# A change to a kernel

A Trainium2 kernel in raw Bass. Each change is traced through the code before it is run; then its result is given, and at the end why.

## The inputs

From the reference program:

~~~python
kernel_name = 'mk_adaln_d1_jaxref_r8_19fe72'
~~~

The reference program's inputs, by name, type and shape:

~~~text
L0_attn_x: float32 [8, 512, 256]
L0_attn_Wq: float32 [2048, 256]
L0_attn_Wk: float32 [512, 256]
L0_attn_Wv: float32 [512, 256]
L0_attn_Wo: float32 [256, 2048]
L0_ffn_gate_w: float32 [15, 256]
L0_ffn_w1: float32 [15, 176, 256]
L0_ffn_w2: float32 [15, 256, 176]
L0_ffn_w3: float32 [15, 176, 256]
L0_ffn_sw1: float32 [176, 256]
L0_ffn_sw2: float32 [256, 176]
L0_ffn_sw3: float32 [176, 256]
L0_c: float32 [8, 256]
L0_wmod: float32 [256, 1536]
~~~

## The kernel

This version passes the check below. Parts that the changes do not touch are left out, as marked.

~~~python
import math
from contextlib import ExitStack
import concourse.bass as bass
from concourse import mybir
def adaln_moe_kernel(nc, x, c_t, wmod, wqkv_t, wo_t, gate_t, w13_t, w2_t, rope, tabc, tokc, out):
    fp32, f16, bf16, u32 = mybir.dt.float32, mybir.dt.float16, mybir.dt.bfloat16, mybir.dt.uint32
    ALU, ACT, AX = mybir.AluOpType, mybir.ActivationFunctionType, mybir.AxisListType
    B, S, D = x.shape
    TT = S // 128
    KK = D // 128
    HD = 128
    NKV = 4
    NH = 16
    GRP = NH // NKV
    NQK = NKV + NH
    NPROJ = (NQK + NKV) * HD
    VAT = NQK * HD
    E = gate_t.shape[1]
# ... lines 19 to 32 left out
    WSCALE = 16.0
    PSCALE = 1024.0
    SCALE = 1.0 / math.sqrt(HD)
    EPS = 1e-5
    NEG = -1e30
    PW = 1280
# ... lines 39 to 41 left out
    with ctx:
        def sb(name, shape, dt, stack=ctx):
            return stack.enter_context(nc.sbuf_tensor(name, shape, dt))
        def sem(name):
            return ctx.enter_context(nc.semaphore(name))
        xs = sb("xs", [128, B * TT, D], fp32)
# ... lines 48 to 53 left out
        wqkv_hi = sb("wqkv_hi", [128, KK, NPROJ], f16, p1)
        wqkv_lo = sb("wqkv_lo", [128, KK, NPROJ], f16, p1)
        ropes = sb("ropes", [128, 2, S], fp32, p1)
# ... lines 57 to 60 left out
        v_hi = sb("v_hi", [128, TT, NKV * HD], f16, p1)
        v_lo = sb("v_lo", [128, TT, NKV * HD], f16, p1)
        pr = sb("pr", [128, GRP, PW], fp32, p1)
        pt_hi = sb("pt_hi", [128, 2, PW], f16, p1)
        pt_lo = sb("pt_lo", [128, 2, PW], f16, p1)
        qk_hi = sb("qk_hi", [128, NQK, S], f16, p1)
        qk_lo = sb("qk_lo", [128, NQK, S], f16, p1)
        wo_hi = sb("wo_hi", [128, NH, D], f16, p1)
        wo_lo = sb("wo_lo", [128, NH, D], f16, p1)
        hT_hi = sb("hT_hi", [128, KK, S], f16, p1)
        hT_lo = sb("hT_lo", [128, KK, S], f16, p1)
        gate_f = sb("gate_f", [128, KK, E], fp32, p1)
        gate_hi = sb("gate_hi", [128, KK, E], f16, p1)
# ... lines 74 to 133 left out
        aT_lo = sb("aT_lo", [HI, 2, 2, 128], f16, p2)
        tcb, zrow = small[:, 0:512], small[:, 512:512 + W]
        sg = small[:, 800:800 + 2 * INTER].rearrange("p (a b) -> p a b", b=INTER)
        hh = small[:, 1152:1152 + 2 * INTER].rearrange("p (a b) -> p a b", b=INTER)
        p2.close()
        p3 = ExitStack()
# ... lines 140 to 161 stand in the diff
        c_exp, silu_step = sem("c_exp"), sem("silu_step")
        mod_product, mod_step = sem("mod_product"), sem("mod_step")
        mod_stored, rows_a_loaded = sem("mod_stored"), sem("rows_a_loaded")
        rows_b_loaded = sem("rows_b_loaded")
        stats_taken, mean_var = sem("stats_taken"), sem("mean_var")
        var_eps, rstd_set = sem("var_eps"), sem("rstd_set")
# ... lines 168 to 183 left out
        probs_transposed, probs_t_hi = sem("probs_transposed"), sem("probs_t_hi")
# ... lines 185 to 219 left out
        choices_added, sum_gated = sem("choices_added"), sem("sum_gated")
        output_ready = sem("output_ready")
        output_stored = sem("output_stored")
        SLOTS = 2
        PTB = 3
# ... lines 225 to 232 stand in the diff
              for h in (1, 0) for k in range(KK)]
        P2 += [(w2_hi[:, m, h * 2048:(h + 1) * 2048], w2_lo[:, m, h * 2048:(h + 1) * 2048], HI, 2048)
               for h in (1, 0) for m in range(2)]
        STAGE_OF = [0, 1, 0, 1, 2, 1, 2, 2]
        STAGED = [16, 16, 32, 48, 16, 32, 32, 48]
# ... lines 238 to 263 left out
        for n in range(6, NQK):
# ... lines 265 to 267 left out
        Q_POS = {n: q for q, (n, m) in enumerate(UNITS) if m is None}
        V_POS = {m: q for q, (n, m) in enumerate(UNITS) if m is not None}
# ... lines 270 to 297 left out
        def carrier():
            nc.vector.tensor_copy(carry[:, 0:1], ident[:, 0:1])
        def pool_carrier(k=1):
            return nc.gpsimd.tensor_tensor(carry[:, k:k + 1], ident[:, 0:1], ident[:, 1:2], ALU.add)
        @block.sync
# ... lines 303 to 328 stand in the diff
                sp.wait_ge(rope_products, N + 1)
                if N >= RSLOTS:
                    sp.wait_ge(qk_rotated, N - RSLOTS + 1)
                sp.dma_start(rt2[0:64, r, :], turn[64:128, r, :]).then_inc(swapped[r], 16)
                sp.dma_start(rt2[64:128, r, :], turn[0:64, r, :]).then_inc(swapped[r], 16)
            sp.wait_ge(ln1_done, TT)
            mod_rows(ra, 1, 0, 2, rows_a_loaded)
            for n in range(NKV):
# ... lines 337 to 344 stand in the diff
                    mod_rows(rb, b, 2, 3, rows_b_loaded)
                    sp.dma_start(hsh[:, (b - 1) * TT:b * TT, :], hm_b[:, :, 0:D]).then_inc(shared_rows_stored, 16)
                if b + 1 < B:
                    sp.wait_ge(ln1_done, (b + 2) * TT)
                    if b + 2 < B:
                        mod_rows(ra, b + 2, 0, 2, rows_a_loaded)
                    for n in range(NKV):
# ... lines 352 to 363 left out
            sp.wait_ge(qk_lo_set, B * NQK)
# ... lines 365 to 374 left out
            for r in range(UNR):
                load_shared(r)
                if r in (2, UNR - 1):
                    of = slice(0, 2) if r == 2 else slice(2, B)
                    sp.dma_start(gates[:, of, :], mscr[of, 5 * D:6 * D].unsqueeze(0).to_broadcast(
# ... lines 380 to 414 left out
        def _(pool):
# ... lines 416 to 433 left out
            def inverse_std(n):
                pool.wait_ge(mean_var, n + 1)
                nc.gpsimd.tensor_tensor(vare[:, :], mv[:, :, 1], cst[:, 0, :], ALU.add).then_inc(var_eps, 1)
                pool.wait_ge(var_eps, n + 1)
                nc.gpsimd.tensor_tensor(rstd[:, :], vare[:, :], cst[:, 1, :], ALU.pow).then_inc(rstd_set, 1)
# ... lines 439 to 443 left out
            def x_add(b, m):
                pool.wait_ge(out_gated, b + 1)
                at = slice(b * TT + 2 * m, b * TT + 2 * m + 2)
                nc.gpsimd.tensor_tensor(xs[:, at, :], xs[:, at, :], xn[:, 2 * m:2 * m + 2, :],
                                        ALU.add).then_inc(x_updated, 1)
            def modulate(b, m):
                tiles = (2 * m, 2 * m + 1)
                for i in tiles:
                    pool.wait_ge(xn_set, b * TT + i + 1)
                    pool.wait_ge(rows_b_loaded, b * 16 + 16)
                    nc.gpsimd.tensor_tensor(hc[:, i, :], xn[:, i, :], rows_b[:, 2, :], ALU.mult).then_inc(ln2_scaled, 1)
                for i in tiles:
                    pool.wait_ge(ln2_scaled, b * TT + i + 1)
                    pool.wait_ge(shared_rows_stored, b * 16 + 16)
                    nc.gpsimd.tensor_tensor(hm_b[:, i, 0:D], hc[:, i, :], rows_b[:, 1, :], ALU.add).then_inc(ln2_done, 1)
            def rope_sum(b, n):
                r = n % RSLOTS
                pool.wait_ge(swapped[r], ((b * NQK + n) // RSLOTS + 1) * 32)
                nc.gpsimd.tensor_tensor(rt1[:, r, :], rt1[:, r, :], rt2[:, r, :], ALU.subtract).then_inc(qk_rotated, 1)
            def normalise(b, h):
                slot = h % GRP
                for q, i in enumerate(STRIPS):
                    w = 128 * (i + 1)
                    p = pr[:, slot, P_AT[i]:P_AT[i] + w]
# ... lines 468 to 483 left out
            def project_phase(b):
                if b > 1:
                    begin_scatter(b - 2)
                for n in range(NKV - 1 if b > 0 else 0, NQK):
# ... lines 488 to 490 left out
                    if n == 4 and b + 1 < B:
                        inverse_std(ln1_s(b + 1))
# ... lines 493 to 501 left out
            def attention(b):
                for h in range(NH):
                    if h + AHEAD < NH:
                        normalise(b, h + AHEAD)
                    if b > 0:
                        if h == 0:
                            inverse_std(ln2_s(b - 1))
                            mean_shift(b - 1)
                        if h == 2 and b > 1:
                            end_scatter(b - 2)
                        if h in (2, 3):
                            modulate(b - 1, h - 2)
                    if b + 1 < B:
# ... lines 515 to 522 stand in the diff
            begin_scatter(B - 2)
            for j in range(2 * TT):
                scatter(j)
            end_scatter(B - 2)
            def down_lo(n):
                hi, lo, p, w = P2[n]
# ... lines 529 to 533 left out
            def shared_add(n):
                pool.wait_ge(result_evacuated, n + 1 + SLOTS)
                x_tile = xs[:, n:n + 1, :].squeeze(1)
                nc.gpsimd.tensor_tensor(x_tile, x_tile, ys[:, n % UNR, :], ALU.add).then_inc(shared_added, 1)
# ... lines 538 to 541 left out
            inverse_std(2 * B - 1)
# ... lines 543 to 563 left out
            for u in range(0, NRT // UNR):
                for r in range(UNR):
                    pool.wait_ge(result_evacuated, u * UNR + (NSH + r + 1 + SLOTS))
                    pool.wait_ge(send_begun, u * UNR + (r + 1))
                    pool_carrier().then_inc(send_begun, 1)
                    nc.gpsimd.indirect_dma_start(
                        out=yd[:, :], out_offset=bass.IndirectOffsetOnAxis(ap=goal[:, r:r + 1], axis=0),
                        in_=ys[:, r, :], in_offset=None, bounds_check=2 * T - 1,
# ... lines 572 to 589 stand in the diff
                               ps[:, rows_bank(n, m), :].rearrange("p (k t) -> p k t", k=KK)).then_inc(rows_t_hi, 1)
            def rot_hi(b, n):
                act.wait_ge(qk_rotated, b * NQK + n + 1)
                nc.scalar.copy(qk_hi[:, n, :], rt1[:, n % RSLOTS, :]).then_inc(qk_hi_set, 1)
            def values_hi(b, m):
                act.wait_ge(v_product, b * TT + (m + 1))
                nc.scalar.activation(v_hi[:, m, :], ps[:, value_bank(m), :], ACT.Copy,
                                     scale=1.0 / WSCALE).then_inc(v_hi_set, 1)
            def exps(b, h, strips=STRIPS):
                H, slot = b * NH + h, h % GRP
                for i in strips:
                    bank, col = S_BANK[i]
                    w = 128 * (i + 1)
                    act.wait_ge(max_ready, H * TT + M_READY[i])
                    nc.scalar.activation(pr[:, slot, P_AT[i]:P_AT[i] + w], ps[:, bank, col:col + w], ACT.Exp,
                                         bias=negm[:, slot, i:i + 1],
                                         accum_out=rsum[:, slot, i:i + 1]).then_inc(exp_done, 1)
            def transposed_p(b, h, parts=range(PTB)):
# ... lines 608 to 613 stand in the diff
                act.wait_ge(pv_product, b * NH + h + 1)
                nc.scalar.activation(qk_hi[:, NKV + h, :], ps[:, 6 + h % 2, :], ACT.Copy,
                                     scale=1.0 / PSCALE).then_inc(head_hi_set, 1)
            def normalise(b, i):
                act.wait_ge(rstd_set, ln2_s(b) + 1)
                act.wait_ge(shift_set, b + 1)
                nc.scalar.activation(xn[:, i, :], xs[:, b * TT + i, :], ACT.Identity, bias=shift[:, i:i + 1],
                                     scale=rstd[:, i:i + 1]).then_inc(xn_set, 1)
# ... lines 622 to 626 left out
            def project_phase(b):
                for n in range(NQK - 2):
# ... lines 629 to 634 left out
            def attention(b):
                for h in range(NH):
# ... lines 637 to 647 left out
                        transposed_p(b, h + 1, (2,))
                    head_hi(b, h)
                    if b > 0 and h in (1, 2):
                        normalise(b - 1, 2 * h - 2)
                        normalise(b - 1, 2 * h - 1)
                    if h in (1, 2):
# ... lines 654 to 659 stand in the diff
                hi, lo, p, w = P2[n]
                st = STAGE[STAGE_OF[n]][0:p, 0:w]
                act.wait_ge(piece_loaded[STAGE_OF[n]], STAGED[n])
                if n < 2 * KK:
                    nc.scalar.activation(hi, st, ACT.Copy, scale=WSCALE).then_inc(up_hi_set, 1)
                else:
# ... lines 666 to 673 stand in the diff
            for n in (4, 2, 5):
                weights_hi(n)
            def weights_hi_part(n, q):
                hi, lo, p, w = P2[n]
                c = slice(q * w // PARTS, (q + 1) * w // PARTS)
                st = STAGE[STAGE_OF[n]][0:p, c]
                act.wait_ge(piece_loaded[STAGE_OF[n]], STAGED[n])
                if n < 2 * KK:
                    nc.scalar.activation(hi[:, c], st, ACT.Copy, scale=WSCALE).then_inc(up_hi_set, 1)
                else:
                    nc.scalar.activation(st, st, ACT.Copy, scale=WSCALE).then_inc(piece_scaled, 1)
# ... lines 685 to 697 left out
            def tile_step(u, r, routed=None):
                for what, n, m, q, home in stages(u, r, routed):
# ... lines 700 to 702 left out
                    if what == "up":
                        act.wait_ge(up_product, n + 1)
                        nc.scalar.activation(sg[:, m % 2, :], ps[:, 2 + m % 2, 0:INTER], ACT.Silu,
                                             scale=1.0 / WSCALE).then_inc(silu_gate, 1)
# ... lines 707 to 715 left out
        def _(dve):
# ... lines 717 to 721 left out
            nc.vector.tensor_scalar(siluT[:, :, :], cE[:, :, :], 1.0, None, ALU.add).then_inc(silu_step, 1)
# ... lines 723 to 726 left out
            def statistics(n, t):
                carrier()
                for i in range(TT):
                    last = nc.vector.bn_stats(bst[:, i, :], xs[:, t + i, :])
# ... lines 731 to 736 left out
            def modulate_first(b, i):
                dve.wait_ge(mean_var, ln1_s(b) + 1)
                dve.wait_ge(rows_a_loaded, b * 16 + 16)
                if b > 2:
                    dve.wait_ge(ln2_scaled, (b - 2) * TT)
                nc.vector.scalar_tensor_tensor(xn[:, i, :], xs[:, b * TT + i, :], mv[:, i, 0:1], rows_a[:, 1, :],
                                               ALU.subtract, ALU.mult).then_inc(ln1_scaled, 1)
            def modulate_first_rest(b, i):
                dve.wait_ge(ln1_scaled, b * TT + i + 1)
                dve.wait_ge(rstd_set, ln1_s(b) + 1)
                nc.vector.scalar_tensor_tensor(hm_a[:, i, :], xn[:, i, :], rstd[:, i:i + 1], rows_a[:, 0, :],
                                               ALU.mult, ALU.add).then_inc(ln1_done, 1)
            def modulate_last(b, i):
                n = ln2_s(b)
                dve.wait_ge(mean_var, n + 1)
                nc.vector.scalar_tensor_tensor(xn[:, i, :], xs[:, b * TT + i, :], mv[:, i, 0:1], rows_b[:, 2, :],
                                               ALU.subtract, ALU.mult).then_inc(xn_set, 1)
                dve.wait_ge(rstd_set, n + 1)
                dve.wait_ge(shared_rows_stored, b * 16 + 16)
                dve.wait_ge(batch_sent, b + 1)
                dve.wait_ge(xn_set, b * TT + i + 1)
                nc.vector.scalar_tensor_tensor(hm_b[:, i, 0:D], xn[:, i, :], rstd[:, i:i + 1], rows_b[:, 1, :],
                                               ALU.mult, ALU.add).then_inc(ln2_done, 1)
# ... lines 760 to 799 stand in the diff
                t = slice(m * 256, (m + 1) * 256)
                nc.vector.tensor_tensor(hT_lo[:, :, t], ps[:, rows_bank(n, m), :].rearrange("p (k t) -> p k t", k=KK),
                                        hT_hi[:, :, t], ALU.subtract).then_inc(rows_t_lo, 1)
            def rot_products(b, n):
                N, r = b * NQK + n, n % RSLOTS
# ... lines 805 to 809 left out
                nc.vector.tensor_tensor(rot[:, r, :, :], ps[:, chunk_bank(n), :].unsqueeze(1).to_broadcast([128, 2, S]),
                                        ropes[:, :, :], ALU.mult).then_inc(rope_products, 1)
            def rot_lo(b, n):
                dve.wait_ge(qk_hi_set, b * NQK + n + 1)
                nc.vector.tensor_tensor(qk_lo[:, n, :], rt1[:, n % RSLOTS, :], qk_hi[:, n, :],
                                        ALU.subtract).then_inc(qk_lo_set, 1)
            def values_lo(b, m):
                dve.wait_ge(v_hi_set, b * TT + (m + 1))
                nc.vector.scalar_tensor_tensor(v_lo[:, m, :], ps[:, value_bank(m), :], 1.0 / WSCALE, v_hi[:, m, :],
# ... lines 819 to 829 left out
            def transposed_p(b, h, parts=range(PTB)):
                for n in parts:
                    bank, at, w = PT_EVAC[n]
                    dve.wait_ge(probs_t_hi, (b * NH + h) * PTB + (n + 1))
                    nc.vector.scalar_tensor_tensor(pt_lo[:, h % 2, at:at + w], ps[:, bank, 0:w], PSCALE,
                                                   pt_hi[:, h % 2, at:at + w], ALU.mult, ALU.subtract).then_inc(probs_t_lo, 1)
            def head_lo(b, h):
                dve.wait_ge(head_hi_set, b * NH + h + 1)
                nc.vector.scalar_tensor_tensor(qk_lo[:, NKV + h, :], ps[:, 6 + h % 2, :], 1.0 / PSCALE,
                                               qk_hi[:, NKV + h, :], ALU.mult, ALU.subtract).then_inc(head_lo_set, 1)
            def residual(b):
                dve.wait_ge(head_projected, b * NH + NH)
                dve.wait_ge(rows_b_loaded, b * 16 + 16)
                if b > 0:
                    dve.wait_ge(ln1_done, min(b + 2, B) * TT)
                nc.vector.scalar_tensor_tensor(xn[:, :, :], ps[:, O_BANK:O_BANK + 2, :].rearrange("p c (t d) -> p (c t) d", d=D),
                                               1.0 / WSCALE, rows_b[:, 0:1, :].to_broadcast([128, TT, D]),
                                               ALU.mult, ALU.mult).then_inc(out_gated, 1)
            def project_phase(b):
                for n in range(NKV - 1 if b > 0 else 0, NQK):
                    if n >= RSLOTS:
                        rot_lo(b, n - RSLOTS)
                    if n - 1 in V_AT:
                        values_lo(b, V_AT[n - 1])
# ... lines 854 to 859 stand in the diff
                                dve.wait_ge(x1_loaded, 16)
                            if b == 1:
                                dve.wait_ge(x_loaded, 16)
                            statistics(ln1_s(b + 1), (b + 1) * TT)
                        if n in LN1_FIRST:
                            modulate_first(b + 1, LN1_FIRST[n])
                        if n in LN1_REST:
                            modulate_first_rest(b + 1, LN1_REST[n])
                    if n in S_AT:
                        maxima(b, S_AT[n])
                    if n - 1 in S_AT:
                        inverse(b, S_AT[n - 1])
                transposed_p(b, 0)
# ... lines 873 to 878 stand in the diff
                        if h == COUNT_AT - 5:
                            router_choice(b - 1)
                        if h == COUNT_AT - 4:
                            router_weights(b - 1)
                        if h == COUNT_AT - 3:
# ... lines 884 to 896 left out
                    if after:
                        if h > NH - NKV:
                            rot_products(b + 1, h - (NH - NKV + 1))
# ... lines 900 to 922 left out
            def router_logits(b):
                dve.wait_ge(logits_ready, b + 1)
                nc.vector.tensor_scalar(lg[:, :, 0:E], ps[:, route_bank(b)[0], 0:TT * 16].rearrange("p (t e) -> p t e", e=16)[:, :, 0:E],
                                        1.0 / WSCALE, None, ALU.mult).then_inc(route_step, 1)
# ... lines 927 to 960 left out
            def expert_rows(b):
                dve.wait_ge(counts_ready, b + 1)
                dve.wait_ge(running_counts, b + 1)
                nc.vector.tensor_tensor(posa[:, 2, :, :], ps[:, route_bank(b)[1], R_AT:R_AT + TT * 16].rearrange("p (t e) -> p t e", e=16)[:, :, 0:E],
                                        run[:, :].unsqueeze(1).to_broadcast([128, TT, E]), ALU.add).then_inc(dest_step, 1)
                dve.wait_ge(dest_step, b * 5 + 2)
                nc.vector.tensor_tensor(run[:, :], run[:, :], ps[:, route_bank(b)[1], R_AT + TT * 16:R_AT + TT * 16 + E], ALU.add).then_inc(running_counts, 1)
            def router_rows(b):
# ... lines 969 to 971 left out
                nc.vector.tensor_reduce(posf[:, :, :], posa[:, 0:2, :, :], AX.X, ALU.add).then_inc(dest_step, 1)
            def router_idxs(b):
                dve.wait_ge(dest_step, b * 5 + 5)
                dve.wait_ge(batch_sent, b + 1)
                nc.vector.tensor_copy(hm_b[:, :, D], posf[:, 1, :])
                nc.vector.tensor_copy(hm_b[:, :, D + 1], tok[:, bass.ds(b * TT, TT)])
# ... lines 978 to 990 stand in the diff
            def weights_lo(n):
                hi, lo, p, w = P2[n]
                dve.wait_ge(up_hi_set, (1, 2, 3, 4)[n])
                nc.vector.scalar_tensor_tensor(lo, STAGE[STAGE_OF[n]][0:p, 0:w], WSCALE, hi, ALU.mult,
                                               ALU.subtract).then_inc(piece_lo_set, 1)
# ... lines 996 to 1006 left out
            def weights_lo_part(n, q):
# ... lines 1008 to 1010 left out
                nc.vector.scalar_tensor_tensor(lo[:, c], STAGE[STAGE_OF[n]][0:p, c], WSCALE, hi[:, c], ALU.mult,
# ... lines 1012 to 1015 left out
            nc.vector.tensor_tensor(xs[:, last_x, :], xs[:, last_x, :], xn[:, :, :], ALU.add).then_inc(x_updated, 1)
# ... lines 1017 to 1030 left out
            def table_counts():
                then(nc.vector.tensor_copy(runu[:, 0:E], run[0:1, :]))
                then(nc.vector.tensor_scalar(runu[:, E:NE], c0(C_E0 + E, 1), float(T), None, ALU.add))
                then(nc.vector.tensor_tensor(cnt, run[:, :], call(C_E0, E), ALU.subtract))
            def table_tiles():
                m = tcb[:, 0:E * 32].rearrange("p (e k) -> p e k", k=32)
                then(nc.vector.tensor_tensor(m, row(cnt, [128, E, 32], 2), row(call(C_K, 32), [128, E, 32], 1), ALU.is_gt))
                then(nc.vector.tensor_reduce(tiles, m, AX.X, ALU.add))
            def table_bases():
# ... lines 1040 to 1042 left out
                then(nc.vector.tensor_reduce(cum, m, AX.X, ALU.add))
                then(nc.vector.tensor_tensor(off, cum, tiles, ALU.subtract))
                then(nc.vector.scalar_tensor_tensor(base, off, -128.0, call(C_E0, E), ALU.mult, ALU.add))
            def table_experts():
                then(nc.vector.tensor_scalar(hot0, cum[0:NRT, :], tok[0:NRT, 0:1], None, ALU.is_le))
                then(nc.vector.tensor_reduce(col[0], hot0, AX.X, ALU.add))
                then(nc.vector.tensor_scalar(hot0, tc[0:NRT, C_J:C_J + E], col[0], None, ALU.is_equal))
                then(nc.vector.tensor_tensor(hot1, hot0, base[0:NRT, :], ALU.mult))
                then(nc.vector.tensor_reduce(col[2], hot1, AX.X, ALU.add))
            def table_starts():
                then(nc.vector.tensor_scalar(col[3], col[0], float(E), None, ALU.is_lt))
                then(nc.vector.tensor_scalar(col[4], tok[0:NRT, 0:1], 128.0, -float(PAD0), ALU.mult, ALU.add))
                then(nc.vector.tensor_tensor(col[5], col[4], col[3], ALU.mult))
                then(nc.vector.scalar_tensor_tensor(col[1], col[2], float(PAD0), col[5], ALU.add, ALU.add))
                then(nc.vector.tensor_copy(trow[:, :], col[1].to_broadcast([NRT, 128])))
            def table_rows():
# ... lines 1059 to 1063 left out
                then(nc.vector.tensor_scalar(rowno[:, :], ps[:, 5, 256:256 + NRT], tok[:, 0:1], None, ALU.add))
# ... lines 1065 to 1100 left out
            def tile_step(u, r, routed=None):
                for what, n, m, q, home in stages(u, r, routed):
                    if what == "t1":
# ... lines 1104 to 1106 left out
                        if home:
# ... lines 1108 to 1113 left out
                            nc.vector.scalar_tensor_tensor(goal[:, m:m + 1], second[:, m:m + 1], float(T),
                                                           xt[:, m, D + 1:D + 2], ALU.mult, ALU.add)
                            nc.vector.scalar_tensor_tensor(gain[:, m:m + 1], second[:, m:m + 1], xt[:, m, D + 3:D + 4],
                                                           xt[:, m, D + 2:D + 3], ALU.mult, ALU.add).then_inc(goal_set, 1)
                    if what == "up":
                        dve.wait_ge(silu_gate, n + 1)
                        nc.vector.scalar_tensor_tensor(hh[:, m % 2, :], ps[:, 2 + m % 2, INTER:2 * INTER], 1.0 / WSCALE,
# ... lines 1121 to 1125 left out
                    if what == "dn":
                        dve.wait_ge(down_product, n + 1)
                        if not home:
# ... lines 1129 to 1133 left out
                            nc.vector.scalar_tensor_tensor(ys[:, m, :], ps[:, 6 + m % 2, 0:D], 1.0 / WSCALE,
# ... lines 1135 to 1141 left out
                        nc.vector.tensor_scalar(ys[:, m, :], ps[:, 6 + m % 2, 0:D], gain[:, m:m + 1], 1.0 / WSCALE,
                                                ALU.mult, ALU.mult).then_inc(result_evacuated, 1)
            run_tiles(tile_step, ahead)
            for b in range(B):
                total = yk[:, b, 0, :, :]
                dve.wait_ge(results_loaded[b], 32)
                nc.vector.tensor_tensor(total, total, yk[:, b, 1, :, :], ALU.add).then_inc(choices_added, 1)
# ... lines 1149 to 1152 left out
                nc.vector.tensor_tensor(total, total, xs[:, b * TT:(b + 1) * TT, :], ALU.add).then_inc(output_ready, 1)
        @block.tensor
        def _(pe):
            def split_product(dst, a_hi, a_lo, b_hi, b_lo, first, last):
                nc.tensor.matmul(dst, a_hi, b_hi, start=first, stop=False, skip_group_check=True)
                nc.tensor.matmul(dst, a_hi, b_lo, start=False, stop=False, skip_group_check=True)
                return nc.tensor.matmul(dst, a_lo, b_hi, start=False, stop=last, skip_group_check=True)
# ... lines 1160 to 1169 stand in the diff
                for i in range(2):
                    for k in range(KK):
                        last = nc.tensor.transpose(ps[:, rows_bank(n, m), k * 256 + i * 128:k * 256 + (i + 1) * 128],
# ... lines 1173 to 1178 stand in the diff
                        pe.wait_ge(rope_products, b * NQK + n + 1)
                    else:
                        pe.wait_ge(v_lo_set, b * TT + m + 1)
                elif q == 0 and b > 0:
                    pe.wait_ge(probs_t_lo, b * NH * PTB)
                elif b > 0:
                    pe.wait_ge(head_lo_set, b * NH + q - 2)
            def project(b, n):
                if n < 3 and b > 0:
                    pe.wait_ge(exp_done, (b * NH - 1) * TT + (1, 3, 4)[n])
                if 3 <= n < 6:
                    pe.wait_ge(rope_products, b * NQK + n - 2)
# ... lines 1191 to 1196 stand in the diff
                                         hT_hi[:, k, :], hT_lo[:, k, :], k == 0, k == KK - 1)
# ... lines 1198 to 1203 stand in the diff
                                         wqkv_hi[:, k, VAT:], wqkv_lo[:, k, VAT:], k == 0, k == KK - 1)
                last.then_inc(v_product, 1)
            def project_out(b, h):
                pe.wait_ge(head_lo_set, b * NH + h + 1)
                if h == 0:
                    pe.wait_ge(probs_t_lo, (b + 1) * NH * PTB)
                for i in range(TT):
                    t = slice(i * 128, (i + 1) * 128)
                    last = split_product(ps[:, O_BANK + i // 2, (i % 2) * D:(i % 2) * D + D], qk_hi[:, h + NKV, t],
                                         qk_lo[:, h + NKV, t], wo_hi[:, h, :], wo_lo[:, h, :], h == 0 and i % 2 == 0, True)
                last.then_inc(head_projected, 1)
            def scores(b, h):
                g = h // GRP
                pe.wait_ge(qk_lo_set, b * NQK + NKV + h + 1)
                for i in STRIPS:
# ... lines 1219 to 1223 left out
                    if i != 2 and h == 0:
                        pe.wait_ge(rope_products, b * NQK + S_CHUNK[i] + 1)
                    split_product(ps[:, bank, col:col + w], qk_hi[:, h + NKV, q], qk_lo[:, h + NKV, q],
                                  qk_hi[:, g, 0:w], qk_lo[:, g, 0:w], True, False)
# ... lines 1228 to 1231 left out
            def transpose_p(b, h):
# ... lines 1233 to 1236 left out
                for j in (0, 1, 3, 2):
# ... lines 1238 to 1240 left out
                    if h == 0 and j == 2:
                        pe.wait_ge(rope_products, b * NQK + NQK - 2)
                    for i in range(j, TT):
                        at = P_AT[i] + 128 * j
                        last = nc.tensor.transpose(ps[:, bank, col + (i - j) * 128:col + (i - j + 1) * 128],
                                                   pr[:, h % GRP, at:at + 128], ident[:, :])
                    if j != 1:
                        last.then_inc(probs_transposed, 1)
            def attend(b, h):
# ... lines 1250 to 1252 left out
                else:
                    pe.wait_ge(v_lo_set, b * TT + TT)
                    pe.wait_ge(rope_products, b * NQK + NQK - 1 + h)
                vs = bass.ds(h // GRP * HD, HD)
                for j in range(TT):
# ... lines 1258 to 1260 left out
                    end = split_product(ps[:, 6 + r, 128 * j:512], v_hi[:, j, vs], v_lo[:, j, vs],
                                        pt_hi[:, r, a], pt_lo[:, r, a], j == 0, j == TT - 1)
                end.then_inc(pv_product, 1)
            def project_phase(b):
                for n in range(NKV if b > 0 else 0, NQK):
                    if b > 0:
                        for h in (0, 1) if n == NKV else (n - NKV + 1,):
# ... lines 1268 to 1275 left out
            def attention(b):
                before, after = b > 0, b + 1 < B
                for h in range(NH):
# ... lines 1279 to 1281 left out
                    elif after:
                        project(b + 1, h - (NH - NKV + 1))
# ... lines 1284 to 1304 left out
                if after:
                    project(b + 1, NKV - 1)
            def logits(b):
                pe.wait_ge(rows_t_lo, ln2_n(b) * 2 + 2)
                for i in range(TT):
                    t = slice(i * 128, (i + 1) * 128)
                    for k in range(KK):
                        last = split_product(ps[:, route_bank(b)[0], i * 16:i * 16 + E], hT_hi[:, k, t], hT_lo[:, k, t],
                                             gate_hi[:, k, :], gate_lo[:, k, :], k == 0, k == KK - 1)
                last.then_inc(logits_ready, 1)
            def count(b):
# ... lines 1316 to 1320 left out
                                         start=(j == 0), stop=(j == i), skip_group_check=True)
                at = R_AT + TT * 16
                for j in range(TT):
                    last = nc.tensor.matmul(ps[:, route_bank(b)[1], at:at + E], ones[:, :], hot16[:, j, :],
                                            start=(j == 0), stop=(j == TT - 1), skip_group_check=True)
# ... lines 1326 to 1332 stand in the diff
                project_phase(b)
                attention(b)
            for h in range(NH):
                project_out(B - 1, h)
            def ahead(g):
                if g == 0:
# ... lines 1339 to 1404 left out
MODSTEPS = 15
# ... lines 1406 to 1410 left out
def kernel(**inputs):
# ... lines 1412 to 1415 left out
    B, S, D = g["L0_attn_x"].shape
    E, INTER, _ = g["L0_ffn_w1"].shape
# ... lines 1418 to 1424 left out
    HD, WSCALE = 128, np.float32(16.0)
    freqs = np.float32(1.0) / np.float32(10000.0) ** (np.arange(0, HD, 2, dtype=np.float32) / np.float32(HD))
    angles = (np.arange(S, dtype=np.float32)[None, :] * freqs[:, None]).astype(np.float64)
    cos, sin = (np.cos(angles) / WSCALE).astype(np.float32), (np.sin(angles) / WSCALE).astype(np.float32)
    rope = np.stack([np.concatenate([cos, cos]), np.concatenate([-sin, sin])])
# ... lines 1430 to 1434 left out
    arrays = {
        "x": g["L0_attn_x"], "c_t": g["L0_c"].T, "wmod": g["L0_wmod"], "wqkv_t": wqkv.T,
        "wo_t": g["L0_attn_Wo"].T, "gate_t": g["L0_ffn_gate_w"].T, "w13_t": w13_t, "w2_t": w2_t,
        "rope": rope, "tabc": tabc, "tokc": np.arange(B * S, dtype=np.float32).reshape(-1, 128).T,
# ... lines 1439 to 1446 left out
~~~

## The check

Each version is built for the chip and then run in the instruction-level simulator with its race detector on. The run must end, and the outputs must be finite and agree with the reference within bounds. A version can fail by a data race, a semaphore race, a deadlock, NaN or inf, wrong values, a read of memory that it has not written, or a refusal by the build. The simulator fills memory that was never written with NaN and refuses most reads of bytes that still belong to an earlier tile.

## Change 1, to the kernel above

~~~diff
--- before.py
+++ after.py
@@ -140,22 +140,23 @@
         yk = sb("yk", [128, B, 2, TT, D], fp32, p3)
         p3.close()
         wst = [pr[:, :, :].rearrange("p a b -> p (a b)")[:, 6 * D:6 * D + NPROJ],
-               xs[:, TT:TT + NPROJ // D, :].rearrange("p a b -> p (a b)")]
+               xs[:, 2 * TT:2 * TT + NPROJ // D, :].rearrange("p a b -> p (a b)")]
         spare = rt2[0:HI, :, :].rearrange("p a b -> p (a b)")
-        wo_st = qk_hi[:, 0:16, :].rearrange("p a b -> p (a b)").bitcast(fp32)
+        wo_st = xs[:, 4 * TT:8 * TT, :].rearrange("p a b -> p (a b)")
         wmod_st = qk_lo[:, 0:12, :].rearrange("p a b -> p (a b)").bitcast(fp32)
-        mrow = pr[0:B, :, :].rearrange("p a b -> p (a b)")[:, 0:6 * D]
-        mneg = v_hi[0:B, :, :].rearrange("p a b -> p (a b)").bitcast(fp32)[:, 0:D]
-        mabs = v_lo[0:B, :, :].rearrange("p a b -> p (a b)").bitcast(fp32)[:, 0:D]
-        mneg2 = v_hi[0:B, :, :].rearrange("p a b -> p (a b)").bitcast(fp32)[:, D:2 * D]
-        mabs2 = v_lo[0:B, :, :].rearrange("p a b -> p (a b)").bitcast(fp32)[:, D:2 * D]
+        mrow_a = pr[0:B, :, :].rearrange("p a b -> p (a b)")[:, 0:2 * D]
+        mrow_b = pt_hi[0:B, :, :].rearrange("p a b -> p (a b)").bitcast(fp32)[:, 0:4 * D]
+        msign = pt_lo[0:B, :, :].rearrange("p a b -> p (a b)").bitcast(fp32)
+        mneg, mabs, mneg2, mabs2 = (msign[:, k * D:(k + 1) * D] for k in range(4))
         ps = ctx.enter_context(nc.psum_tensor("ps", [128, 8, 512], fp32))
         mscr = nc.dram_tensor("mod_rows", (B, 6 * D), fp32, kind="Internal").ap()
         hd = nc.dram_tensor("expert_in", (NE * REG, W), fp32, kind="Internal").ap()
         yd = nc.dram_tensor("results", (2 * T, D), fp32, kind="Internal").ap()
         c_loaded = sem("c_loaded")
         x0_loaded, x1_loaded, x_loaded = sem("x0_loaded"), sem("x1_loaded"), sem("x_loaded")
-        wqkv_loaded, wo_loaded = sem("wqkv_loaded"), sem("wo_loaded")
+        wmod_loaded = [sem(f"wmod_loaded{k}") for k in range(2)]
+        wqkv_loaded = [sem(f"wqkv_loaded{k}") for k in range(4)]
+        wo_loaded = sem("wo_loaded")
         small_loaded = sem("small_loaded")
         consts_set = sem("consts_set")
         weights_hi_set, weights_lo_set = sem("weights_hi_set"), sem("weights_lo_set")
@@ -225,8 +226,10 @@
         AHEAD = 3
         LN2_AT, LN1_AT, COUNT_AT = 4, 10, 13
         O_BANK, LG_BANK, R_BANK = 3, 7, 6
-        SPANS = ((0, NKV * HD, WSCALE), (NKV * HD, VAT, WSCALE * SCALE), (VAT, NPROJ, WSCALE))
-        NPIECE = 3 * KK + 2
+        QMID = NKV * HD + (VAT - NKV * HD) // 2
+        SPANS = ((0, NKV * HD, WSCALE), (NKV * HD, QMID, WSCALE * SCALE), (QMID, VAT, WSCALE * SCALE), (VAT, NPROJ, WSCALE))
+        WO_PARTS = 4
+        NPIECE = 4 * KK + WO_PARTS + 1
         ROUTE = 8
         PIECE = NE * INTER
         P2 = [(w13_hi[:, k, h * PIECE:(h + 1) * PIECE], w13_lo[:, k, h * PIECE:(h + 1) * PIECE], 128, PIECE)
@@ -303,26 +306,30 @@
         def _(sp):
             sp.sem_inc(shared_rows_stored, 16)
             sp.dma_start(cT[:, :, :], c_t.rearrange("(k p) b -> p k b", p=128)).then_inc(c_loaded, 16)
-            sp.dma_start(wmod_st.rearrange("p (k n) -> p k n", k=KK),
-                         wmod.rearrange("(k p) n -> p k n", p=128)).then_inc(c_loaded, 16)
+            wm = wmod_st.rearrange("p (k n) -> p k n", k=KK)
+            wmod_k = wmod.rearrange("(k p) n -> p k n", p=128)
+            sp.dma_start(wm[:, :, 0:2 * D], wmod_k[:, :, 0:2 * D]).then_inc(wmod_loaded[0], 16)
             sp.dma_start(xs[:, 0:TT, :], xd[:, 0:TT, :]).then_inc(x0_loaded, 16)
-            for k in range(KK):
-                sp.dma_start(wst[k], wqkv_t[k * 128:(k + 1) * 128, :]).then_inc(wqkv_loaded, 16)
-            sp.dma_start(ropes[:, :, :], rope.rearrange("c p s -> p c s")).then_inc(small_loaded, 16)
-            sp.dma_start(gate_f[:, :, :], gate_t.rearrange("(k p) e -> p k e", p=128)).then_inc(small_loaded, 16)
+            def load_span(s):
+                a, b, f = SPANS[s]
+                for k in range(KK):
+                    sp.dma_start(wst[k][:, a:b], wqkv_t[k * 128:(k + 1) * 128, a:b]).then_inc(wqkv_loaded[s], 16)
+            load_span(0)
+            sp.dma_start(wm[:, :, 2 * D:], wmod_k[:, :, 2 * D:]).then_inc(wmod_loaded[1], 16)
             sp.dma_start(tc[:, :], tabc.rearrange("(a n) -> a n", a=1).to_broadcast([128, tabc.shape[0]])).then_inc(small_loaded, 16)
             sp.dma_start(tok[:, :], tokc[:, :]).then_inc(small_loaded, 16)
-            sp.dma_start(wo_st.rearrange("p (h d) -> p h d", h=NH),
-                         wo_t.rearrange("(h p) d -> p h d", p=128)).then_inc(wo_loaded, 16)
-            sp.wait_ge(mod_step, MODSTEPS)
-            sp.dma_start(mscr[:, :], mrow).then_inc(mod_stored, 16)
-            sp.wait_ge(mod_stored, 16)
             def mod_rows(dst, b, a, n, done):
                 sp.dma_start(dst, mscr[bass.ds(b, 1), a * D:(a + n) * D].to_broadcast([128, n * D])).then_inc(done, 16)
             ra, rb = (t[:, :, :].rearrange("p a b -> p (a b)") for t in (rows_a, rows_b))
+            sp.wait_ge(mod_step, 2)
+            sp.dma_start(mscr[:, 0:2 * D], mrow_a).then_inc(mod_stored, 16)
+            sp.wait_ge(mod_stored, 16)
             mod_rows(ra, 0, 0, 2, rows_a_loaded)
-            mod_rows(rb, 0, 2, 3, rows_b_loaded)
-            sp.wait_ge(weights_lo_set, NPIECE)
+            load_span(1)
+            sp.dma_start(ropes[:, :, :], rope.rearrange("c p s -> p c s")).then_inc(small_loaded, 16)
+            sp.dma_start(gate_f[:, :, :], gate_t.rearrange("(k p) e -> p k e", p=128)).then_inc(small_loaded, 16)
+            load_span(2)
+            load_span(3)
             sp.dma_start(xs[:, TT:2 * TT, :], xd[:, TT:2 * TT, :]).then_inc(x1_loaded, 16)
             def swap_halves(b, n):
                 N, r = b * NQK + n, n % RSLOTS
@@ -337,8 +344,18 @@
                 swap_halves(0, n)
             for b in range(B):
                 for n in range(NKV, NQK):
+                    if b == 0 and n == 8:
+                        sp.wait_ge(weights_lo_set, 4 * KK)
+                        sp.dma_start(wo_st.rearrange("p (h d) -> p h d", h=NH),
+                                     wo_t.rearrange("(h p) d -> p h d", p=128)).then_inc(wo_loaded, 16)
+                    if b == 0 and n == NQK - 2:
+                        sp.wait_ge(mod_step, 16)
+                        sp.dma_start(mscr[:, 2 * D:], mrow_b).then_inc(mod_stored, 16)
+                        sp.wait_ge(mod_stored, 32)
+                        mod_rows(rb, 0, 2, 3, rows_b_loaded)
                     swap_halves(b, n)
                 if b == 0:
+                    sp.wait_ge(weights_lo_set, 4 * KK + WO_PARTS)
                     sp.dma_start(xs[:, 2 * TT:, :], xd[:, 2 * TT:, :]).then_inc(x_loaded, 16)
                 if b > 0:
                     sp.wait_ge(ln2_done, b * TT)
@@ -515,8 +532,8 @@
                         if h > NH - NKV:
                             rope_sum(b + 1, h - (NH - NKV + 1))
             pool.wait_ge(consts_set, 12)
+            inverse_std(0)
             pool.wait_ge(small_loaded, 64)
-            inverse_std(0)
             for b in range(B):
                 project_phase(b)
                 attention(b)
@@ -572,18 +589,21 @@
                         oob_is_err=False).then_inc(result_sent[r], 16)
         @block.scalar
         def _(act):
-            act.wait_ge(c_loaded, 32)
+            act.wait_ge(c_loaded, 16)
             nc.scalar.activation(cE[:, :, :], cT[:, :, :], ACT.Exp, scale=-1.0).then_inc(c_exp, 1)
-            act.wait_ge(wqkv_loaded, 32)
-            for k in range(KK):
-                for a, b, f in SPANS:
-                    nc.scalar.activation(wqkv_hi[:, k, a:b], wst[k][:, a:b], ACT.Copy,
-                                         scale=f).then_inc(weights_hi_set, 1)
-            act.wait_ge(wo_loaded, 16)
-            nc.scalar.activation(wo_hi[:, :, :].rearrange("p a b -> p (a b)"), wo_st, ACT.Copy,
-                                 scale=WSCALE).then_inc(weights_hi_set, 1)
-            act.wait_ge(small_loaded, 64)
-            nc.scalar.activation(gate_hi[:, :, :], gate_f[:, :, :], ACT.Copy, scale=WSCALE).then_inc(weights_hi_set, 1)
+            def span_hi(s):
+                a, b, f = SPANS[s]
+                act.wait_ge(wqkv_loaded[s], 32)
+                for k in range(KK):
+                    nc.scalar.activation(wqkv_hi[:, k, a:b], wst[k][:, a:b], ACT.Copy, scale=f).then_inc(weights_hi_set, 1)
+            def wo_hi_part(q):
+                w = NH // WO_PARTS
+                act.wait_ge(wo_loaded, 16)
+                nc.scalar.activation(wo_hi[:, q * w:(q + 1) * w, :].rearrange("p a b -> p (a b)"),
+                                     wo_st[:, q * w * D:(q + 1) * w * D], ACT.Copy, scale=WSCALE).then_inc(weights_hi_set, 1)
+            def gate_weights_hi():
+                act.wait_ge(small_loaded, 64)
+                nc.scalar.activation(gate_hi[:, :, :], gate_f[:, :, :], ACT.Copy, scale=WSCALE).then_inc(weights_hi_set, 1)
             def rows_hi(n, m):
                 act.wait_ge(rows_transposed, n * 2 + m + 1)
                 nc.scalar.copy(hT_hi[:, :, m * 256:(m + 1) * 256],
@@ -608,6 +628,8 @@
                 for n in parts:
                     bank, at, w = PT_EVAC[n]
                     act.wait_ge(probs_transposed, (b * NH + h) * PTB + (n + 1))
+                    if b == 0 and h == 0 and n == 0:
+                        act.wait_ge(mod_stored, 32)
                     nc.scalar.activation(pt_hi[:, h % 2, at:at + w], ps[:, bank, 0:w], ACT.Copy,
                                          scale=PSCALE).then_inc(probs_t_hi, 1)
             def head_hi(b, h):
@@ -654,6 +676,10 @@
                         rot_hi(b, NQK - 3 + h)
                     if b > 0 and h == LN2_AT + 3:
                         router_exps(b - 1)
+                    if b == 0 and 3 <= h < 3 + WO_PARTS:
+                        wo_hi_part(h - 3)
+                    if b == 0 and h == 3 + WO_PARTS:
+                        gate_weights_hi()
                     if b == B - 1 and h in (9, 11):
                         weights_hi((h - 9) // 2)
             def weights_hi(n):
@@ -666,8 +692,11 @@
                     nc.scalar.activation(st, st, ACT.Copy, scale=WSCALE).then_inc(piece_scaled, 1)
                     act.wait_ge(piece_scaled, n - 2 * KK + 1)
                     nc.scalar.copy(hi, st).then_inc(piece_hi_set, 1)
+            span_hi(0)
             for m in range(2):
                 rows_hi(0, m)
+            for s in (1, 2, 3):
+                span_hi(s)
             for b in range(B):
                 project_phase(b)
                 attention(b)
@@ -760,40 +789,45 @@
             dve.wait_ge(x0_loaded, 16)
             statistics(0, 0)
             dve.wait_ge(mod_product, 1)
-            nc.vector.tensor_copy(mrow, ps[0:B, 5:8, :].rearrange("p a b -> p (a b)")).then_inc(mod_step, 1)
+            nc.vector.tensor_copy(mrow_a, ps[0:B, 5, :]).then_inc(mod_step, 1)
             dve.wait_ge(mod_step, 1)
-            for a in (1, 4):
-                m = mrow[:, a * D:(a + 1) * D]
+            nc.vector.tensor_scalar(mrow_a[:, D:], mrow_a[:, D:], 1.0, None, ALU.add).then_inc(mod_step, 1)
+            def other_rows():
+                dve.wait_ge(mod_product, 2)
+                nc.vector.tensor_copy(mrow_b, ps[0:B, 6:8, :].rearrange("p a b -> p (a b)")).then_inc(mod_step, 1)
+                dve.wait_ge(mod_step, 3)
+                m = mrow_b[:, 2 * D:3 * D]
                 nc.vector.tensor_scalar(m, m, 1.0, None, ALU.add).then_inc(mod_step, 1)
-            for j, (a, neg, ab) in enumerate(((2, mneg, mabs), (5, mneg2, mabs2))):
-                m = mrow[:, a * D:(a + 1) * D]
+            def gate_rows(j):
+                a, neg, ab = ((0, mneg, mabs), (3, mneg2, mabs2))[j]
+                m = mrow_b[:, a * D:(a + 1) * D]
                 nc.vector.tensor_scalar(neg, m, -1.0, None, ALU.mult).then_inc(mod_step, 1)
-                dve.wait_ge(mod_step, 4 + 6 * j)
+                dve.wait_ge(mod_step, 5 + 6 * j)
                 nc.vector.tensor_tensor(ab, m, neg, ALU.max).then_inc(mod_step, 1)
-                dve.wait_ge(mod_step, 5 + 6 * j)
+                dve.wait_ge(mod_step, 6 + 6 * j)
                 nc.vector.tensor_scalar(neg, m, 0.0, 2.0, ALU.is_ge, ALU.mult).then_inc(mod_step, 1)
                 nc.vector.tensor_scalar(ab, ab, 0.25, None, ALU.max).then_inc(mod_step, 1)
-                dve.wait_ge(mod_step, 7 + 6 * j)
+                dve.wait_ge(mod_step, 8 + 6 * j)
                 nc.vector.tensor_scalar(neg, neg, 1.0, None, ALU.subtract).then_inc(mod_step, 1)
-                dve.wait_ge(mod_step, 8 + 6 * j)
+                dve.wait_ge(mod_step, 9 + 6 * j)
                 nc.vector.tensor_tensor(m, neg, ab, ALU.mult).then_inc(mod_step, 1)
-            n = 0
-            for k in range(KK):
-                for a, b, f in SPANS:
-                    n += 1
-                    dve.wait_ge(weights_hi_set, n)
+            def span_lo(s):
+                a, b, f = SPANS[s]
+                for k in range(KK):
+                    dve.wait_ge(weights_hi_set, s * KK + k + 1)
                     nc.vector.scalar_tensor_tensor(wqkv_lo[:, k, a:b], wst[k][:, a:b], f,
                                                    wqkv_hi[:, k, a:b], ALU.mult, ALU.subtract).then_inc(weights_lo_set, 1)
-            def other_weights_lo():
-                dve.wait_ge(weights_hi_set, n + 1)
-                nc.vector.scalar_tensor_tensor(wo_lo[:, :, :].rearrange("p a b -> p (a b)"), wo_st, WSCALE,
-                                               wo_hi[:, :, :].rearrange("p a b -> p (a b)"),
+            def wo_lo_part(q):
+                w = NH // WO_PARTS
+                dve.wait_ge(weights_hi_set, 4 * KK + q + 1)
+                nc.vector.scalar_tensor_tensor(wo_lo[:, q * w:(q + 1) * w, :].rearrange("p a b -> p (a b)"),
+                                               wo_st[:, q * w * D:(q + 1) * w * D], WSCALE,
+                                               wo_hi[:, q * w:(q + 1) * w, :].rearrange("p a b -> p (a b)"),
                                                ALU.mult, ALU.subtract).then_inc(weights_lo_set, 1)
-                dve.wait_ge(weights_hi_set, n + 2)
+            def gate_weights_lo():
+                dve.wait_ge(weights_hi_set, NPIECE)
                 nc.vector.scalar_tensor_tensor(gate_lo[:, :, :], gate_f[:, :, :], WSCALE, gate_hi[:, :, :],
                                                ALU.mult, ALU.subtract).then_inc(weights_lo_set, 1)
-                dve.wait_ge(weights_lo_set, NPIECE)
-                dve.wait_ge(small_loaded, 64)
                 nc.vector.tensor_copy(run[:, :], tc[:, C_E0:C_E0 + E]).then_inc(running_counts, 1)
             def rows_lo(n, m):
                 dve.wait_ge(rows_t_hi, n * 2 + m + 1)
@@ -854,6 +888,10 @@
                     if n == 18 and b > 0:
                         residual(b - 1)
                     rot_products(b, n)
+                    if b == 0 and n in (1, 3):
+                        span_lo(2 + n // 2)
+                    if b == 0 and n in (8, 10):
+                        gate_rows(n // 2 - 4)
                     if b + 1 < B:
                         if n == 4:
                             if b == 0:
@@ -873,6 +911,10 @@
             def attention(b):
                 before, after = b > 0, b + 1 < B
                 def between_heads(h):
+                    if b == 0 and 3 <= h < 3 + WO_PARTS:
+                        wo_lo_part(h - 3)
+                    if b == 0 and h == 3 + WO_PARTS:
+                        gate_weights_lo()
                     if before:
                         if h == LN2_AT + 2:
                             router_logits(b - 1)
@@ -978,13 +1020,17 @@
                 nc.vector.tensor_copy(hm_b[:, :, D + 2], wtp[:, 0, :])
                 nc.vector.tensor_tensor(hm_b[:, :, D + 3], wtp[:, 1, :], wtp[:, 0, :], ALU.subtract)
                 nc.vector.tensor_copy(idxs[:, :, :], posf[:, :, :]).then_inc(dest_rows_ready, 1)
-            for i in range(TT):
-                modulate_first(0, i)
-            for i in range(TT):
-                modulate_first_rest(0, i)
+            span_lo(0)
+            for m in range(2):
+                for i in (2 * m, 2 * m + 1):
+                    modulate_first(0, i)
+                for i in (2 * m, 2 * m + 1):
+                    modulate_first_rest(0, i)
             for m in range(2):
                 rows_lo(0, m)
-            other_weights_lo()
+            other_rows()
+            dve.wait_ge(small_loaded, 64)
+            span_lo(1)
             for b in range(B):
                 project_phase(b)
                 attention(b)
@@ -1160,10 +1206,13 @@
             pe.wait_ge(silu_step, 3)
             wm = wmod_st.rearrange("p (k n) -> p k n", k=KK)
             for j in range(3):
+                if j < 2:
+                    pe.wait_ge(wmod_loaded[j], 16)
                 for k in range(KK):
                     last = nc.tensor.matmul(ps[0:B, 5 + j, :], siluT[:, k, :], wm[:, k, j * 512:(j + 1) * 512],
                                             start=(k == 0), stop=(k == KK - 1))
-            last.then_inc(mod_product, 1)
+                if j != 1:
+                    last.then_inc(mod_product, 1)
             pe.wait_ge(consts_set, 12)
             def rows_transpose(hm, n, m, done, b):
                 pe.wait_ge(done, b * TT + 2 * m + 2)
@@ -1173,6 +1222,8 @@
                                                    hm[:, 2 * m + i, k * 128:(k + 1) * 128], ident[:, :])
                 last.then_inc(rows_transposed, 1)
             def unit_free(b, q):
+                if b == 0 and q < 3:
+                    pe.wait_ge(mod_step, 3)
                 if q >= 3:
                     n, m = UNITS[q - 3]
                     if m is None:
@@ -1191,6 +1242,8 @@
                 if n >= 6:
                     unit_free(b, Q_POS[n])
                 pe.wait_ge(rows_t_lo, ln1_n(b) * 2 + 2)
+                if b == 0 and n in (0, NKV, NKV + (NQK - NKV) // 2):
+                    pe.wait_ge(weights_lo_set, KK * {0: 1, NKV: 2}.get(n, 3))
                 w = slice(n * 128, (n + 1) * 128)
                 for k in range(KK):
                     last = split_product(ps[:, chunk_bank(n), :], wqkv_hi[:, k, w], wqkv_lo[:, k, w],
@@ -1198,6 +1251,8 @@
                 last.then_inc(qk_product, 1)
             def project_v(b, m):
                 unit_free(b, V_POS[m])
+                if b == 0 and m == 0:
+                    pe.wait_ge(weights_lo_set, 4 * KK)
                 t = slice(m * 128, (m + 1) * 128)
                 for k in range(KK):
                     last = split_product(ps[:, value_bank(m), :], hT_hi[:, k, t], hT_lo[:, k, t],
@@ -1326,7 +1381,6 @@
                 last.then_inc(counts_ready, 1)
             for m in range(2):
                 rows_transpose(hm_a, 0, m, ln1_done, 0)
-            pe.wait_ge(weights_lo_set, 3 * KK)
             for b in range(B):
                 if b == 1:
                     pe.wait_ge(weights_lo_set, NPIECE)
~~~

### Trace

**Step 1. Inventory, in the diff's order.**
- Views: `wst[1]` moves to xs tiles 2·TT and up. `wo_st` moves from qk_hi to xs 4·TT..8·TT. `mrow` splits into `mrow_a` (pr) and `mrow_b` (pt_hi). The sign temporaries move to pt_lo.
- Semaphores: `wmod_loaded[2]` and `wqkv_loaded[4]` are new.
- Constants: four SPANS, WO_PARTS = 4, NPIECE = 4·KK + 5.
- SP: split wmod load, per-span loads, two mscr stores, wo load at n = 8, x_loaded behind a weights_lo_set wait.
- Pool: inverse_std(0) before the small_loaded wait.
- ACT: `span_hi`, `wo_hi_part`, `gate_weights_hi`, a mod_stored wait in transposed_p, new call sites.
- DVE: mod rows in two stages, gate rows at n = 8, 10, spans 2, 3 at n = 1, 3, wo and gate parts in `between_heads`.
- PE: three mod matmul groups on banks 5..7 with two increments, a mod_step wait in unit_free, weight waits in project and project_v.

**Step 2. Do the views fit?** NPROJ = 24·128 = 3072. The code and the input shapes give TT = 4, KK = 2, D = 256; `NPROJ // D` is 12 tiles and a 512-column bank holds 2·D. `wst[1]` is xs tiles 8..19. `wo_st` is tiles 16..31, 4096 fp32, equal to NH·D. That needs B ≥ 8, and the 32 tile thresholds `call(C_K, 32)` fit T = 4096, so B = 8. pt_hi flattened is 2560 f16, or 1280 fp32. `mrow_b` takes 1024 and four sign slices take 1024 of pt_lo. `ps[0:B, 5, :]` gives 512 and banks 6:8 give 1024, matching both copies. All fit.

**Step 3. Does wo_st clobber wst[1] in tiles 16..19?** The wo load follows `sp.wait_ge(weights_lo_set, 4 * KK)`, which is 8. Those eight increments are the two lo pieces of each of four spans, and each lo piece waits for its hi piece. Both readers are therefore done. x_loaded writes tiles 8..31 after weights_lo_set ≥ 12, which is four wo lo parts more, each behind its hi part. x1 writes tiles 4..7, which neither stage touches, so its lost wait is not missed.

**Step 4. pr.** `mrow_a` is flat 0..511, and `wst[0]` is 1536..4607. Could exps overwrite either early? Slot 0 is 0..1279. Its first exp needs scores, which need hT, which needs ln1_done and rows_a_loaded. SP issued that load after mod_stored ≥ 16, so the store has read `mrow_a`. Slots 1..3 hold weights read last by span_lo(3) at DVE n = 3. The exps wait for max_ready from DVE maxima, which need q chunks from 4 on and stand later in that FIFO queue.

**Step 5. mod_step count.** Copy 1, add 2, other copy 3, scale add 4. gate_rows(0) gives 5..10 and gate_rows(1) gives 11..16. For j = 0 the waits 5, 6, 8, 9 stand after increments 5, 6, 8, 9; for j = 1 they are 11, 12, 14, 15. Each same-engine dependence has its wait, as the Trainium skill on VectorE requires. Row indices 2, 4, 5 become 0, 2, 3 of `mrow_b`. SP waits 2 for the first store, and by then both adds are complete; it waits 16 for the second.

**Step 6. pt_hi and pt_lo.** ACT's first pt_hi write is part 0 of head 0, and `act.wait_ge(mod_stored, 32)` stands before it. Later parts stand behind it in FIFO. pt_lo is used only by DVE, with the gate rows at n = 8, 10 ahead of transposed_p. Can the mod_stored wait close a cycle? SP reaches n = 18 after swap 17, so it needs rope_products ≥ 18. ACT attention does rot_hi from 18 on, and ACT project_phase covers the earlier ones. DVE at n = 17 needs only rot_lo(17 − RSLOTS). The gate rows wait only on mod_step. No cycle shows in the printed lines.

**Step 7. PSUM banks 5..7.** mod_product 1 comes with bank 5 complete, while PE continues in banks 6, 7; the DVE copy reads bank 5 alone. mod_product reaches 2 after j = 2, before `other_rows` reads. Who may overwrite banks 6, 7 first? Attention puts PV in `6 + h % 2`. The b > 0 branches of unit_free (`head_lo_set, b * NH + q - 2`) point to units 1 and 2 using those banks and unit 0 a transpose bank. The new `pe.wait_ge(mod_step, 3)` for q < 3 covers all three. Chunks 0..5 take the score banks by their waits. The early row transposes use `rows_bank(0, m)`, which is left out; if it named 6 or 7 they would precede `other_rows`. The printed lines do not show that, and the question remains a residual risk.

**Step 8. Start-up order.** SP issues both wmod parts, x0, span 0, tc and tok before waiting for mod_step 2. PE needs wmod_loaded[0] at j = 0, then wmod_loaded[1] at j = 1. DVE takes mod_product 1, and its span_lo(0) needs weights_hi_set 1 and 2, given by ACT from wqkv_loaded[0] = 32. ropes and gate bring small_loaded to 64 once rows_a is issued. DVE waits 64 only after rows_lo and other_rows. modulate runs 0, 1, rest 0, 1, then 2, 3, and PE's waits are 2 and 4. Pool's inverse_std reads cst under consts_set ≥ 12; the setters are left out. c_loaded now ends at 16; the printed ACT waiter asks 16, and DVE's lines before siluT are left out.

**Step 9. Weight waits on PE.** Chunk 0 waits 2. Chunk 4 waits 4. Chunk 12 waits 6, and QMID = 1536 = 12·128. V waits 8. DVE sets 5, 6 at n = 1 and 7, 8 at n = 3, which need only chunks up to 3. Per-span loads give 32 on each semaphore, so no partial count is mistaken. wo and gate weights are first used from b = 1, after NPIECE = 13.

**Step 10. wo parts in attention(0).** ACT does wo_hi_part(h − 3) after head_hi(h), for h = 3..6. DVE waits weights_hi_set 9..12 in `between_heads(h)`, then 13 at h = 7. head_hi(h) needs pv_product(h), which needs DVE's pt_lo of head h. That piece is made one head ahead if DVE follows ACT's `transposed_p(b, h + 1, ...)` pattern. The call site of between_heads is left out, so a cycle cannot be shown. SP's wo load waits only for value 8, set early. `run` is copied after small_loaded and its increment precedes expert_rows(0) in b = 1.

**Step 11. rows_b.** The first load follows mod_stored ≥ 32, so every mscr column it reads is stored. residual(0) waits for 16. The early rows_a loads read only columns 0..2D.

**Step 12. Weighing.** No printed line fails. The riskiest new access is the reuse of xs tiles 16..19 by wo_st and then by x; the waits for 8 and 12 on weights_lo_set close it. The remaining doubts are the hidden rows_bank and the place of between_heads. The forecast is that the version will pass, with a deadlock or PSUM race as the alternative.

Verdict before the run: it passes the check (chance of passing: 79 in 100).

### Result

The version passed the check. It also gave the right result on a Trainium2 chip.

## Why change 1 passed

A near version failed with a data race:

~~~text
RaceCondition: Single-core race (core 0)
WRITE(pt_hi) without proper synchronization with prior op READ(pt_hi) that updates mod_stored to 32, but this WRITE only waited on mod_stored >= 16. The prior op is SDMA packets on HWDGE queue of SP (qSPDynamicHW) engines 0,1,2,3,4,5,6,7 (#57 on engine 0).
Prior Instruction I-147 :  SP DMACopy wait:S[mod_step]>=16 out=[dt.float32@mod_rows_set+512:[[1536, 8], [1, 1024]]] in=[dt.float32@pt_hi_set:[[1280, 8], [1, 1024]]] queue=qSPDynamicHW mode=Copy oob_is_err=True cce_op=AluOpType.bypass single_packet=False ant_dge_precooked=True  update:S[mod_stored]+=16
[cut]
~~~

From that version to this one:

~~~diff
--- before.py
+++ after.py
@@ -629,4 +629,6 @@
                     bank, at, w = PT_EVAC[n]
                     act.wait_ge(probs_transposed, (b * NH + h) * PTB + (n + 1))
+                    if b == 0 and h == 0 and n == 0:
+                        act.wait_ge(mod_stored, 32)
                     nc.scalar.activation(pt_hi[:, h % 2, at:at + w], ps[:, bank, 0:w], ACT.Copy,
                                          scale=PSCALE).then_inc(probs_t_hi, 1)
~~~

The change borrows `pt_hi` as `mrow_b`: 8 rows of 1024 fp32, which SP's second store to `mscr` reads. The easiest break is ACT's first probability write into `pt_hi`, in `transposed_p`, while that DMA is still reading.

The store adds 16 to `mod_stored`, bringing it to 32, because the first store already gave 16. The near version lacked any wait for 32 in front of ACT's write. Its message names exactly that: `I-147`, reading `pt_hi_set` as `[[1280, 8], [1, 1024]]`, "updates mod_stored to 32, but this WRITE only waited on mod_stored >= 16". The writer's own instruction is cut from the message. It is likely the `pt_hi` activation, since the only differing lines stand just before it.

`act.wait_ge(mod_stored, 32)` closes the pair. Its place at `h == 0 and n == 0` suffices if part 0 of head 0 is the first `pt_hi` write. The call order is partly left out, but the race detector accepts it. ACT runs its queue in order, so later parts stand behind the wait.

The rule comes from the message and from the Trainium skill on DMA: the data movement is known finished only at the full completion count. The code supplies the count of 32.

The trace in hindsight. Step 6 decided it: it named this write and this wait, and the near version's message confirms it.

False words:
- Step 5, "by then both adds are complete": at `mod_step` 2 one copy and one add are complete. The other add is increment 4, in `mrow_b`.
- Step 6, "pt_lo is used only by DVE": PE's `attend` reads `pt_lo[:, r, a]`.
- Step 6, "needs only rot_lo(17 − RSLOTS)": DVE also calls `rot_products(b, n)` there.
- Step 9, "which need only chunks up to 3": `span_lo(3)` also waits for `weights_hi_set` 7 and 8.

Steps 6, 7, 8 and 10 rested partly on left-out lines. The pass settles, for the simulator, the doubts on `rows_bank` and `between_heads`. The chip's right result is a separate run.

To carry over. When a change lends a compute buffer to an early staging store, check that the engine which first rewrites the buffer waits for that store's own completion count, added to the earlier counts on a shared semaphore, or for work that follows such a wait on another engine, as with `mrow_a` in Step 4.
